# A change to a kernel

A Trainium2 kernel in Tile. Each change is traced through the code before it is run; then its result is given, and at the end why.

## The inputs

From the reference program:

~~~python
kernel_name = 'mk_xattn_ffn_d1_seqx_r4_3b9cda'
~~~

The reference program's inputs, by name, type and shape:

~~~text
x: float32 [8, 256, 512]
ctx_2048: float32 [8, 256, 512]
mask_Bx1x2048_fk1: float32 [8, 1, 512]
L0_xattn_Wq: float32 [256, 256]
L0_xattn_bq: float32 [256]
L0_xattn_Wk: float32 [256, 256]
L0_xattn_bk: float32 [256]
L0_xattn_Wv: float32 [256, 256]
L0_xattn_bv: float32 [256]
L0_ffn_router_w: float32 [8, 512]
L0_ffn_shared_gate: float32 [352, 512]
L0_ffn_shared_up: float32 [352, 512]
L0_ffn_shared_down: float32 [512, 352]
L0_ffn_w_gate: float32 [8, 352, 512]
L0_ffn_w_up: float32 [8, 352, 512]
L0_ffn_w_down: float32 [8, 512, 352]
~~~

## The kernel

This version passes the check below. Parts that the changes do not touch are left out, as marked.

~~~python
from collections import deque
from contextlib import ExitStack
# ... lines 3 to 12 stand in the diff
PSUM = bass.MemoryType.PSUM
P = 128
B, C, T = 8, 256, 512
HEADS, HD = 16, 16
E, I = 8, 352
NKC = T // P
ICH = [(0, 128), (128, 128), (256, 96)]
BIG = 1.0e6
# ... lines 21 to 26 stand in the diff
    tc: tile.TileContext,
    x: bass.AP,
    src: bass.AP,
    mask: bass.AP,
    Wq: bass.AP,
    bq: bass.AP,
    Wk: bass.AP,
    bk: bass.AP,
    Wv: bass.AP,
    bv: bass.AP,
    router_w: bass.AP,
    shared_gate: bass.AP,
    shared_up: bass.AP,
    shared_down: bass.AP,
    w_gate: bass.AP,
    w_up: bass.AP,
    w_down: bass.AP,
    out: bass.AP,
):
    nc = tc.nc
    ctx.enter_context(tc.manual_schedule())
    def pool(name, bufs, **kw):
        return ctx.enter_context(tc.tile_pool(name=name, bufs=bufs, **kw))
    const = pool("const", 1)
    wts = pool("wts", 1)
    one = pool("one", 1)
# ... lines 53 to 59 stand in the diff
    turn = [0]
    def evacuate(dst, ps):
        turn[0] ^= 1
        if turn[0]:
            nc.vector.tensor_copy(dst, ps)
        else:
            nc.scalar.copy(dst, ps)
    S = {}
    def load_batch(b, queues=None):
        q1, q2 = queues or (nc.sync, nc.sync)
        xt = two.tile([P, 2, T], F32, tag="x", name=f"x{b}")
        q1.dma_start(out=xt, in_=x[b].rearrange("(h p) t -> p h t", p=P))
        mb = one.tile([P, T], F32, tag="mb", name=f"mb{b}")
        q2.dma_start(out=mb, in_=mask[b, 0].partition_broadcast(P))
        ct = one.tile([P, 2, T], F32, tag="ctx", name=f"ctx{b}")
# ... lines 75 to 81 stand in the diff
    load_batch(0, (nc.sync, nc.scalar))
    wk_nat, wv_nat = load_square(Wk), load_square(Wv)
    ident = const.tile([P, P], F32, name="ident")
# ... lines 85 to 91 stand in the diff
        for a in range(2):
            row = NG * side + 2 * a
            nc.scalar.dma_start(out=bnat[row : row + 2, :, a, :], in_=by_group[a])
    alpha = const.tile([P, 2, 2, NG // 2], F32, name="alpha")
    beta = const.tile([P, 2, 2], F32, name="beta")
    mine = const.tile([P, 2], F32, name="mine")
    pt = ps_m.tile([P, 2, 2, NG // 2], F32, tag="mm", name="pt")
    nc.tensor.transpose(
        pt.rearrange("p s a c -> p (s a c)"), bnat.rearrange("r j a d -> r (j a d)"), ident[: 2 * NG, : 2 * NG]
    )
    nc.vector.tensor_scalar(alpha[:, 0], pt[:, 0], 0.25, None, ALU.mult)
    nc.vector.tensor_copy(alpha[:, 1], pt[:, 1])
    for a in range(2):
        r = HD * (1 - a)
        R0, R1, R2 = (rowis[:, r + i : r + i + 1] for i in range(3))
        nc.vector.tensor_reduce(mine[:, a : a + 1], rowis[:, HD * a : HD * a + HD], AX.X, ALU.add)
        nc.vector.tensor_scalar(beta[:, 0, a : a + 1], R0, -BIG, None, ALU.mult)
        nc.vector.tensor_add(beta[:, 1, a : a + 1], R0, R1)
        for R, big in ((R1, -BIG), (R0, BIG)):
            nc.vector.scalar_tensor_tensor(
                alpha[:, 0, a], R.to_broadcast([P, 2]), big, alpha[:, 0, a], ALU.mult, ALU.add
            )
        nc.vector.tensor_sub(alpha[:, 1, a], alpha[:, 1, a], R1.to_broadcast([P, 2]))
        nc.vector.tensor_add(beta[:, 1, a : a + 1], beta[:, 1, a : a + 1], R2)
    mhalf = const.tile([P, 1], F32, name="mhalf")
    nc.gpsimd.memset(mhalf, -0.5)
# ... lines 118 to 129 stand in the diff
    def turn_square(nat):
        pt = ps_m.tile([P, 2, 2, P], F32, tag="mm", name="pt")
        for kc in range(2):
            for oh in range(2):
                nc.tensor.transpose(pt[:, kc, oh, :], nat[:, oh, kc * P : (kc + 1) * P], ident)
        return pt.rearrange("p k o c -> p k (o c)")
    guT = wts.tile([P, E, 2, NKC, I], BF16, name="guT")
    dT = wts.tile([P, E, 3, T], BF16, name="dT")
# ... lines 138 to 144 stand in the diff
            nc.tensor.transpose(pt[:, kc, :], nat[:, kc * P : (kc + 1) * P], ident[:E, :E])
        nc.vector.tensor_copy(sguT[:, 1, :, I:], pt)
# ... lines 147 to 153 stand in the diff
                for kc in range(NKC):
                    nc.tensor.transpose(pt[:, kc, :n], nat[:n, kc * P : (kc + 1) * P], ident[:n, :n])
# ... lines 156 to 162 stand in the diff
                for ic, (i0, n) in enumerate(ICH):
                    nc.tensor.transpose(pt[:n, ic, :], nat[:, i0 : i0 + n], ident)
                cols = slice(hc * P, (hc + 1) * P)
                evacuate(dst[:, 0:2, cols], pt[:, 0:2, :])
                evacuate(dst[: ICH[2][1], 2, cols], pt[: ICH[2][1], 2, :])
            return go
        def of(gate, up, down, gu, d):
            for m, W in ((0, gate), (1, up)):
                for ic in range(3):
                    yield lambda W=W, m=m, ic=ic: up_rows(W, gu[:, m], ic)
            for hc in range(NKC):
                yield lambda hc=hc: down_rows(down, d, hc)
        todo = []
        for ex in [None] + list(range(E)):
            if ex is None:
                todo += of(shared_gate, shared_up, shared_down, sguT, sdT)
            else:
                todo += of(w_gate[ex], w_up[ex], w_down[ex], guT[:, ex], dT[:, ex])
        ahead = deque()
        def one_more():
            while todo and len(ahead) < 3:
                ahead.append(todo.pop(0)())
            ahead.popleft()()
        return [(0.5, one_more)] * len(todo)
    def norm_stats(row):
        mv = four.tile([P, 2], F32, tag="mv", name="mv")
        st = two.tile([P, 6], F32, tag="st", name="st")
        nc.vector.bn_stats(st, row)
        nc.vector.bn_aggr(mv, st)
        ve = two.tile([P, 1], F32, tag="ve", name="ve")
        nc.vector.tensor_scalar(ve, mv[:, 1:2], EPS, None, ALU.add)
# ... lines 194 to 196 left out
    def mask_context(b):
        s = S[b]
        for i in range(2):
            nc.gpsimd.tensor_mul(s["ctx"][:, i, :], s["ctx"][:, i, :], s["mb"])
    def start_stats(b, i):
        s = S[b]
        s["stats", i] = norm_stats(s["x"][:, i, :])
    def start_norm(b, engine):
        s = S[b]
        s["xm"] = xm = one.tile([P, 2, T], F32, tag="xm", name=f"xm{b}")
        for i in range(2):
            mv, rs = s["stats", i]
            nc.vector.tensor_scalar(xm[:, i, :], s["x"][:, i, :], mv[:, 0:1], rs, ALU.subtract, ALU.mult)
        for i in range(2):
            engine.tensor_mul(xm[:, i, :], xm[:, i, :], s["mb"])
    def project_v(b, only=None):
        if only in (None, 0):
            V = two.tile([P, 4, HEADS // 2, 3, HD], F32, tag="V", name=f"V{b}")
            nc.gpsimd.memset(V[:, :, :, 1, :].rearrange("p s h d -> p (s h) d"), 1.0)
            S[b]["V"] = V
        V = S[b]["V"]
        ct = S[b]["ctx"]
        by_pair = lambda t: t.rearrange("p (h o d) -> p o h d", o=2, d=HD)
        for sc in range(4) if only is None else [only]:
            ps = ps_m.tile([P, C], F32, tag="mm", name="psv")
            for kc in range(2):
                nc.tensor.matmul(
                    ps, ct[:, kc, sc * P : (sc + 1) * P], WvT[:, kc, :], start=(kc == 0), stop=(kc == 1)
                )
            for odd in range(2):
                nc.vector.scalar_tensor_tensor(
                    V[:, sc, :, 2 * odd, :],
                    by_pair(bvb)[:, odd], mcol[:, b * 4 + sc : b * 4 + sc + 1], by_pair(ps)[:, odd],
                    ALU.mult, ALU.add,
# ... lines 231 to 241 stand in the diff
                )
                EXTRA[G + a, side] = t
    def project_qk(G, side):
        b, g = divmod(G, NG)
        W, rhs = ((WqT, S[b]["xm"]), (WkT, S[b]["ctx"]))[side]
        ps = ps_m.tile([P, T], F32, tag="mm", name="psk" if side else "psq")
        for kc in range(2):
            nc.tensor.matmul(
                ps, W[:, kc, g // 2].rearrange("p j a d -> p (j a d)"), rhs[:, kc, :],
                start=(kc == 0), stop=(kc == 1),
            )
        for a in range(2):
            t = four.tile([P, T], F32, tag="qk"[side], name=f"{'qk'[side]}{G + a}")
            nc.vector.scalar_tensor_tensor(
                t, ps, mine[:, a : a + 1], EXTRA.pop((G + a, side)), ALU.mult, ALU.add
            )
            QK.setdefault(G + a, []).append(t)
    def row_max(G, tci, half, tag="s1"):
        q, k = QK[G]
        ps = ps_s.tile([P, 2, T], F32, tag=tag, name=tag)
        for jj in range(2):
            r = slice(32 * (2 * half + jj), 32 * (2 * half + jj) + 32)
            nc.tensor.matmul(ps[:, jj, :], q[r, tci * P : (tci + 1) * P], k[r, :], start=True, stop=True)
        c0 = 64 * half + HD * (1 - G % 2) + 2
        nc.vector.reduce_max(NM[G % 2][:, tci, c0 : c0 + 33 : 32], ps, axis=AX.X)
    def take_max(G):
        q, _ = QK[G]
        ps = ps_m.tile([P, T], F32, tag="mm", name="psn")
        for tci in range(NSTEP):
            nc.tensor.transpose(ps[:, tci * P : (tci + 1) * P], NM[G % 2][:, tci, :], ident)
        nc.vector.tensor_sub(q, q, ps)
    ET = {}
    def exp_scores(G, sc, half):
        q, k = QK[G]
        if (G, sc) not in ET:
            ET[G, sc] = {}
        ps = ps_s.tile([P, 2, T], F32, tag="s2", name="s2")
        for jj in range(2):
            r = slice(32 * (2 * half + jj), 32 * (2 * half + jj) + 32)
            nc.tensor.matmul(ps[:, jj, :], k[r, sc * P : (sc + 1) * P], q[r, :], start=True, stop=True)
        e = three.tile([P, 2, T], F32, tag="e", name="e")
        nc.scalar.activation(e, ps, AF.Exp)
        ET[G, sc][half] = e
    AVT = {}
    def attend(G, sc):
        b, g = divmod(G, NG)
        V = S[b]["V"]
        if sc == 0:
            AVT[G] = ps_av.tile([P, T], F32, tag="av", name="av")
        et = ET.pop((G, sc))
# ... lines 292 to 300 left out
    def divide_copy(G):
        u = one.tile([P, T], F32, tag="u", name=f"u{G}")
        nc.scalar.copy(u, AVT.pop(G))
        UT[G] = u
    OT = {}
    def divide(G):
        b, g = divmod(G, NG)
        u = UT.pop(G)
        ps = ps_m.tile([P, NSTEP, P], F32, tag="mm", name="psd")
        for tci in range(NSTEP):
            nc.tensor.transpose(ps[:, tci, :], u[:, tci * P : (tci + 1) * P], ident)
        if g % 2 == 0:
            OT[b, g // 2] = one.tile([P, NSTEP, 2, 4, HD], F32, tag="O", name=f"O{G}")
        blocks = ps.rearrange("p c (h k d) -> p (c h) k d", k=4, d=HD)
        rd = two.tile([P, 2 * NSTEP, 2, 1], F32, tag="rd16", name="rd")
        nc.vector.reciprocal(rd[:, :, :, 0], blocks[:, :, 1:3, 0])
        m = mcol[:, 4 * b : 4 * b + 4].rearrange("p (c o) -> p c o", o=1)
        by_c = rd.rearrange("p (c h) o x -> p c (h o x)", h=2)
        nc.vector.tensor_mul(by_c, by_c, m.to_broadcast([P, NSTEP, 4]))
        for o in range(2):
            nc.vector.tensor_mul(
                OT[b, g // 2][:, :, g % 2, o::2, :],
                ps.rearrange("p c (h k d) -> p c h k d", k=4, d=HD)[:, :, :, 3 * o, :],
                rd.rearrange("p (c h) o x -> p c h o x", h=2)[:, :, :, o, :].to_broadcast([P, NSTEP, 2, HD]),
            )
    def residual(b, tt):
        s = S[b]
        ps = ps_m.tile([P, T], F32, tag="mm", name="psx")
# ... lines 329 to 335 stand in the diff
        S[b]["tstats", tt] = norm_stats(S[b]["acc", tt])
    def token_norm(b, tt):
        s = S[b]
        acc = s["acc", tt]
        mv, rs = s.pop(("tstats", tt))
        xn = one.tile([P, T], F32, tag="rd", name="xn")
# ... lines 342 to 361 stand in the diff
        def logits():
            ps = ps_m.tile([P, 2, E], F32, tag="mm", name="psr")
            for tt in range(2):
                nc.tensor.transpose(ps[:, tt, :], S[b]["logT"][:, tt * P : (tt + 1) * P], ident[:E, :E])
            t["w"] = sm("w")
            nc.vector.tensor_copy(t["w"], ps)
        def shift():
            w, m = t["w"], sm("m", 1)
            nc.vector.reduce_max(m[:, :, 0], w, axis=AX.X)
            nc.vector.tensor_sub(w, w, wide(m))
            nc.scalar.activation(w, w, AF.Exp)
        def weights():
            w, m = t["w"], sm("m", 1)
            nc.vector.reduce_sum(m[:, :, 0], w, axis=AX.X)
            nc.vector.reciprocal(m, m)
            nc.vector.tensor_mul(w, w, wide(m))
# ... lines 378 to 384 stand in the diff
        def first(i):
            first, hit = sm("first", 1), t[i]
            nc.vector.reduce_max(first[:, :, 0], hit, axis=AX.X)
            nc.vector.tensor_tensor(hit, hit, wide(first), ALU.is_equal)
            if i == 0:
                t["left"] = sm("left")
# ... lines 391 to 405 stand in the diff
        def product(ps, m, ic, more=0):
            i0, n = ICH[ic]
            n += more
            xT = get()
            for kc in range(NKC):
                nc.tensor.matmul(
                    ps, gu[:, m, kc, i0 : i0 + n], xT[:, kc, :], start=(kc == 0), stop=(kc == NKC - 1)
                )
        def whole(m):
            t[m] = ps_m.tile([P, 2, C], F32, tag="mm", name="pg" if m == 0 else "pu")
        def gate():
            th = two.tile([P, 2, C], F32, tag="th", name="th")
# ... lines 418 to 424 stand in the diff
            if m == 0:
                t["gu"] = ps_m.tile([P, 2, C], F32, tag="mm", name="pgu")
            product(t["gu"][:n, m, :], m, 2) if e is not None or m == 0 else product(t["gu"][: n + E, m, :], m, 2, E)
        def last():
            th = two.tile([P, C], F32, tag="th", name="th")
            nc.scalar.activation(th[:n, :], t["gu"][:n, 0, :], AF.Tanh, scale=0.5)
            nc.vector.scalar_tensor_tensor(hs[e][:n, 2, :], th[:n, :], 1.0, t["gu"][:n, 1, :], ALU.add, ALU.mult)
            if e is None:
                S[b]["logT"] = logT = one.tile([E, C], F32, tag="logT", name="logT")
                nc.scalar.copy(logT, t["gu"][n : n + E, 1, :])
        def part(m, ic, *more):
            def go():
                if ic == 0:
                    whole(m)
                product(t[m][:, ic, :], m, ic)
# ... lines 440 to 448 stand in the diff
        ps = ps_m.tile([P, T], F32, tag="mm", name="psy")
        for ic, (i0, n) in enumerate(ICH):
            nc.tensor.matmul(
                ps, h[:n, ic, tt * P : (tt + 1) * P], d[:n, ic, :], start=(ic == 0), stop=(ic == 2)
            )
        acc = s["acc", tt]
        scale = 0.5 if e is None else s["comb"][:, tt, e : e + 1]
        nc.vector.scalar_tensor_tensor(acc, ps, scale, acc, ALU.mult, ALU.add)
    def ffn_units(b):
        hs = {}
        def gu_of(e):
            if e is None:
                return gate_up(lambda: S[b]["xT"], sguT, F32, "s", hs, e, b)
            return gate_up(lambda: S[b]["xTb"], guT[:, e], BF16, "", hs, e, b)
        def down_of(e):
            d = sdT if e is None else dT[:, e]
            cost = 2.6 if e is None else 0.66
# ... lines 466 to 501 stand in the diff
            for a in range(2):
                by_row = pt[:, kc, :].rearrange("p (c a j d) -> p c a j d", c=2, a=2, j=4)[:, :, a]
                at = dst[:, kc, :, :, a, :]
                if scale == 1.0:
                    nc.scalar.copy(at, by_row)
                else:
                    nc.scalar.mul(at, by_row, scale)
# ... lines 509 to 515 stand in the diff
    nc.tensor.transpose(pt, mnat, ident[: B * 4, : B * 4])
# ... lines 517 to 522 stand in the diff
        if r % 2 == 1 and r < 8:
            project_v(0, r // 2)
        if r == 7:
            take_max(0)
        if r == 0:
# ... lines 528 to 588 stand in the diff
                    mask_context(b + 1)
                if g == 1 and h in (2, 3) and b + 1 < B:
                    start_stats(b + 1, h - 2)
                if g == 1 and h == 5 and b + 1 < B:
# ... lines 593 to 616 stand in the diff
    "L0_ffn_router_w", "L0_ffn_shared_gate", "L0_ffn_shared_up", "L0_ffn_shared_down",
    "L0_ffn_w_gate", "L0_ffn_w_up", "L0_ffn_w_down",
]
_OUTS = [((B, C, T), "float32")]
def kernel(**inputs):
    import numpy as _np
    import concourse.bacc as _bacc
    import concourse.tile as _tile
    from concourse import mybir as _mybir
    from concourse.bass_utils import run_bass_kernel_spmd as _run
    nc = _bacc.Bacc("TRN2", target_bir_lowering=False, num_devices=1)
    arrays, args = {}, []
    for name in _INS:
        a = _np.ascontiguousarray(inputs[name])
        arrays[f"in_{name}_dram"] = a
        args.append(nc.dram_tensor(f"in_{name}_dram", a.shape, _mybir.dt.from_np(a.dtype), kind="ExternalInput").ap())
    for i, (shape, dtype) in enumerate(_OUTS):
        dt = _mybir.dt.from_np(_np.dtype(dtype))
        args.append(nc.dram_tensor(f"out_{i}_dram", shape, dt, kind="ExternalOutput").ap())
# ... lines 636 to 640 left out
~~~

## The check

Each version is built for the chip and then run in the instruction-level simulator with its race detector on. The run must end, and the outputs must be finite and agree with the reference within bounds. A version can fail by a data race, a semaphore race, a deadlock, NaN or inf, wrong values, a read of memory that it has not written, or a refusal by the build. The simulator fills memory that was never written with NaN and refuses most reads of bytes that still belong to an earlier tile. Tile gives a tile its slot at its first write; tiles of one tag take their slots in the order in which the code first writes them, while other ready work may be reordered; a deadlock over slots is found when the kernel is built.

## Change 1, to the kernel above

~~~diff
--- before.py
+++ after.py
@@ -3,10 +3,11 @@
 import concourse.bass as bass
 import concourse.tile as tile
 from concourse import mybir
-from concourse.masks import make_identity
+from concourse.masks import make_identity, make_upper_triangular
 from concourse._compat import with_exitstack
 F32 = mybir.dt.float32
 BF16 = mybir.dt.bfloat16
+I32 = mybir.dt.int32
 AF = mybir.ActivationFunctionType
 ALU = mybir.AluOpType
 AX = mybir.AxisListType
@@ -21,6 +22,9 @@
 EPS = 1e-5
 NG = 4
 NSTEP = 4
+NB = B - 1
+ROWS = 2 * NB * P
+NT = 2 * 2 * NB + E - 1
 @with_exitstack
 def xattn_ffn_kernel(
     ctx: ExitStack,
@@ -53,7 +57,8 @@
     two = pool("two", 2)
     three = pool("three", 3)
     four = pool("four", 4)
-    seven = pool("seven", 7)
+    six = pool("six", 6)
+    dram = pool("dram", 1, space=bass.MemoryType.DRAM)
     ps_s = pool("ps_s", 1, space=PSUM)
     ps_av = pool("ps_av", 1, space=PSUM)
     ps_m = pool("ps_m", 3, space=PSUM)
@@ -75,7 +80,7 @@
         q1.dma_start(out=ct, in_=src[b].rearrange("(h p) t -> p h t", p=P))
         S[b] = {"x": xt, "mb": mb, "ctx": ct}
     def load_square(W):
-        nat = seven.tile([P, 2, C], F32, tag="acc", name="wnat")
+        nat = six.tile([P, 2, C], F32, tag="acc", name="wnat")
         nc.scalar.dma_start(out=nat, in_=W.rearrange("(o p) c -> p o c", p=P))
         return nat
     wq_nat = load_square(Wq)
@@ -85,7 +90,7 @@
     make_identity(nc, ident)
     rowis = const.tile([P, 32], F32, name="rowis")
     nc.vector.tensor_reduce(rowis, ident.rearrange("p (j r) -> p r j", j=4), AX.X, ALU.add)
-    bnat = seven.tile([2 * NG, 4, 2, HD], F32, tag="acc", name="bnat")
+    bnat = six.tile([2 * NG, 4, 2, HD], F32, tag="acc", name="bnat")
     nc.vector.memset(bnat, 0.0)
     for side, bias in enumerate((bq, bk)):
         by_group = bias.rearrange("(c a j d) -> a c j d", a=2, j=4, d=HD)
@@ -118,12 +123,37 @@
     rank = const.tile([P, E], F32, name="rank")
     for e in range(E):
         nc.gpsimd.memset(rank[:, e : e + 1], float(E - e))
+    identb = const.tile([P, P], BF16, name="identb")
+    nc.gpsimd.tensor_copy(identb, ident)
+    before = const.tile([P, P], BF16, name="before")
+    make_upper_triangular(nc, before, 1.0, diag=False)
+    onesb = const.tile([P, P], BF16, name="onesb")
+    nc.gpsimd.memset(onesb, 1.0)
+    base0 = const.tile([P, E], F32, name="base0")
+    upto = const.tile([P, E, E], F32, name="upto")
+    nc.gpsimd.memset(upto, 0.0)
+    for e in range(E):
+        nc.gpsimd.memset(base0[:, e : e + 1], float(ROWS * e))
+        nc.gpsimd.memset(upto[:, e, : e + 1], 1.0)
+    tv = const.tile([P, NT], F32, name="tv")
+    nc.gpsimd.iota(tv, [[1, NT]], channel_multiplier=0, allow_small_or_imprecise_dtypes=True)
+    HIT = const.tile([P, NB, 2, 2, E], F32, name="HIT")
+    POS = const.tile([P, NB, 2, 2], F32, name="POS")
+    WT = const.tile([P, NB, 2, 2], F32, name="WT")
+    HZ = []
+    for i in range(2):
+        hz = const.tile([P, 3 * P], BF16, name=f"hz{i}")
+        nc.gpsimd.memset(hz[:, I:], 0.0)
+        HZ.append(hz)
     bvb = const.tile([P, C], F32, name="bvb")
     NM = []
     for i in range(2):
         nm = const.tile([P, NSTEP, P], F32, name=f"nm{i}")
         nc.gpsimd.memset(nm, 0.0)
         NM.append(nm)
+    xs = dram.tile([E * ROWS, T], BF16, name="xs")
+    ys = dram.tile([NT * P, T], F32, name="ys")
+    ACC = [[dram.tile([P, T], F32, name=f"accd{b}_{tt}") for tt in range(2)] for b in range(NB)]
     WqT = wts.tile([P, 2, 2, 4, 2, HD], F32, name="WqT")
     WkT = wts.tile([P, 2, 2, 4, 2, HD], F32, name="WkT")
     WvT = wts.tile([P, 2, C], F32, name="WvT")
@@ -138,7 +168,7 @@
     sguT = wts.tile([P, 2, NKC, I + E], F32, name="sguT")
     sdT = wts.tile([P, 3, T], F32, name="sdT")
     def load_router():
-        nat = seven.tile([E, T], F32, tag="acc", name="wnat")
+        nat = six.tile([E, T], F32, tag="acc", name="wnat")
         nc.sync.dma_start(out=nat, in_=router_w)
         pt = ps_m.tile([P, NKC, E], F32, tag="mm", name="pt")
         for kc in range(NKC):
@@ -147,7 +177,7 @@
     def weight_thunks():
         def up_rows(W, dst, ic):
             i0, n = ICH[ic]
-            nat = seven.tile([P, T], F32, tag="acc", name="wnat")
+            nat = six.tile([P, T], F32, tag="acc", name="wnat")
             nc.sync.dma_start(out=nat[:n, :], in_=W[i0 : i0 + n, :])
             def go():
                 pt = ps_m.tile([P, NKC, P], F32, tag="mm", name="pt")
@@ -156,7 +186,7 @@
                 evacuate(dst[:, :, i0 : i0 + n], pt[:, :, :n])
             return go
         def down_rows(W, dst, hc):
-            nat = seven.tile([P, I], F32, tag="acc", name="wnat")
+            nat = six.tile([P, I], F32, tag="acc", name="wnat")
             nc.sync.dma_start(out=nat, in_=W[hc * P : (hc + 1) * P, :])
             def go():
                 pt = ps_m.tile([P, 3, P], F32, tag="mm", name="pt")
@@ -231,11 +261,11 @@
                 )
     QK = {}
     EXTRA = {}
-    def extra_rows(G, engine):
+    def extra_rows(G, side, engine):
         b, g = divmod(G, NG)
-        for side in range(2):
+        if True:
             for a in range(2):
-                t = two.tile([P, T], F32, tag=f"extra{side}", name=f"extra{side}_{G + a}")
+                t = three.tile([P, T], F32, tag="extra", name=f"extra{side}_{G + a}")
                 engine.tensor_scalar(
                     t, S[b]["mb"], alpha[:, side, a, g // 2 : g // 2 + 1], beta[:, side, a : a + 1],
                     ALU.mult, ALU.add,
@@ -329,7 +359,7 @@
         O = OT.pop((b, tt)).rearrange("p c g j d -> p c (g j d)")
         for tci in range(NSTEP):
             nc.tensor.transpose(ps[:, tci * P : (tci + 1) * P], O[:, tci, :], ident)
-        acc = seven.tile([P, T], F32, tag="acc", name=f"acc{b}_{tt}")
+        acc = six.tile([P, T], F32, tag="acc", name=f"acc{b}_{tt}")
         nc.vector.tensor_add(acc, s["x"][:, tt, :], ps)
         s["acc", tt] = acc
     def token_stats(b, tt):
@@ -342,20 +372,30 @@
         nc.vector.tensor_scalar(xn, acc, mv[:, 0:1], rs, ALU.subtract, ALU.mult)
         nc.gpsimd.tensor_add(acc, acc, xn)
         s["xn", tt] = xn
+    LATE = {}
+    def late(tag):
+        if tag not in LATE:
+            LATE[tag] = one.tile([P, 4, T], BF16, tag=tag, name="late_" + tag)
+        return LATE[tag]
     def turn_tokens(b, tt):
         s = S[b]
         xn = s.pop(("xn", tt))
         if tt == 0:
-            s["xT"] = two.tile([P, NKC, C], F32, tag="xT", name=f"xT{b}")
-            s["xTb"] = two.tile([P, NKC, C], BF16, tag="xTb", name=f"xTb{b}")
+            s["xT"] = one.tile([P, NKC, C], F32, tag="xT", name=f"xT{b}")
+            if b >= NB:
+                s["xTb"] = late("xm")[:, 0:2, :].rearrange("p a (k c) -> p (a k) c", c=C)
         ps = ps_m.tile([P, NKC, P], F32, tag="mm", name="pst")
         for kc in range(NKC):
             nc.tensor.transpose(ps[:, kc, :], xn[:, kc * P : (kc + 1) * P], ident)
         cols = slice(tt * P, (tt + 1) * P)
         nc.scalar.copy(s["xT"][:, :, cols], ps)
-        nc.gpsimd.tensor_copy(s["xTb"][:, :, cols], s["xT"][:, :, cols])
+        if b >= NB:
+            nc.gpsimd.tensor_copy(s["xTb"][:, :, cols], s["xT"][:, :, cols])
+        else:
+            s["xnb", tt] = two.tile([P, T], BF16, tag="xnb", name="xnb")
+            nc.gpsimd.tensor_copy(s["xnb", tt], xn)
     def route(b):
-        sm = lambda nm, n=E: two.tile([P, 2, n], F32, tag="r_" + nm, name=nm)
+        sm = lambda nm, n=E: one.tile([P, 2, n], F32, tag="r_" + nm, name=nm)
         wide = lambda t: t.to_broadcast([P, 2, E])
         rank2 = rank.rearrange("p (o e) -> p o e", o=1).to_broadcast([P, 2, E])
         t = {}
@@ -378,7 +418,7 @@
         def pick(i):
             left = t["w"] if i == 0 else t["left"]
             best = sm("best", 1)
-            t[i] = hit = sm(f"hit{i}")
+            t[i] = hit = HIT[:, b, i] if b < NB else sm(f"hit{i}")
             nc.vector.reduce_max(best[:, :, 0], left, axis=AX.X)
             nc.vector.tensor_tensor(hit, left, wide(best), ALU.is_equal)
             nc.vector.tensor_mul(hit, hit, rank2)
@@ -391,15 +431,205 @@
                 nc.vector.scalar_tensor_tensor(t["left"], hit, -2.0, t["w"], ALU.mult, ALU.add)
         def combine():
             nc.vector.tensor_add(t[0], t[0], t[1])
-            comb16 = two.tile([P, 2, E], BF16, tag="r_comb16", name="comb16")
+            comb16 = one.tile([P, 2, E], BF16, tag="r_comb16", name="comb16")
             nc.vector.tensor_mul(comb16, t["w"], t[0])
             comb = sm("comb")
             nc.vector.tensor_scalar(comb, comb16, 0.5, None, ALU.mult)
             S[b]["comb"] = comb
+        def of_choice(x):
+            return x.rearrange("p (o t) e -> p o t e", o=1).to_broadcast([P, 2, 2, E])
+        def share():
+            w16 = one.tile([P, 2, E], BF16, tag="r_comb16", name="comb16")
+            nc.vector.tensor_copy(w16, t["w"])
+            part = one.tile([P, 2, 2, E], F32, tag="r_part", name="part")
+            nc.vector.scalar_tensor_tensor(part, HIT[:, b], 0.5, of_choice(w16), ALU.mult, ALU.mult)
+            nc.vector.reduce_sum(WT[:, b], part, axis=AX.X)
+            t["h16"] = h16 = one.tile([P, 2, E], BF16, tag="r_h16", name="h16")
+            nc.vector.tensor_add(h16, t[0], t[1])
+        def count():
+            h16 = t["h16"]
+            ps = ps_m.tile([P, 3, E], F32, tag="mm", name="psc")
+            nc.tensor.matmul(ps[:, 0], before, h16[:, 0], start=True, stop=True)
+            nc.tensor.matmul(ps[:, 1], before, h16[:, 1], start=True, stop=False)
+            nc.tensor.matmul(ps[:, 1], onesb, h16[:, 0], start=False, stop=True)
+            nc.tensor.matmul(ps[:, 2], onesb, h16[:, 0], start=True, stop=False)
+            nc.tensor.matmul(ps[:, 2], onesb, h16[:, 1], start=False, stop=True)
+            start = NEXT[0]
+            t["row"] = row = sm("row")
+            nc.vector.tensor_tensor(
+                row, ps[:, 0:2], start.rearrange("p (o e) -> p o e", o=1).to_broadcast([P, 2, E]), ALU.add
+            )
+            NEXT[0] = two.tile([P, E], F32, tag="r_next", name="next")
+            nc.vector.tensor_add(NEXT[0], start, ps[:, 2])
+        def place():
+            part = one.tile([P, 2, 2, E], F32, tag="r_part", name="part")
+            nc.vector.tensor_mul(part, HIT[:, b], of_choice(t["row"]))
+            nc.vector.reduce_sum(POS[:, b], part, axis=AX.X)
+            at = two.tile([P, 2, 2], I32, tag="r_at", name="at")
+            nc.vector.tensor_copy(at, POS[:, b])
+            for tt in range(2):
+                for i in range(2):
+                    nc.gpsimd.indirect_dma_start(
+                        xs[:, :], bass.IndirectOffsetOnAxis(ap=at[:, i, tt : tt + 1], axis=0),
+                        S[b]["xnb", tt][:, :], None,
+                    )
         return [
             (0.15, logits), (0.0, shift), (0.0, weights), (0.0, lambda: pick(0)), (0.0, lambda: first(0)),
-            (0.0, lambda: pick(1)), (0.0, lambda: first(1)), (0.0, combine),
-        ]
+            (0.0, lambda: pick(1)), (0.0, lambda: first(1)),
+        ] + ([(0.0, share), (0.4, count), (0.0, place)] if b < NB else [(0.0, combine)])
+    NEXT = [base0]
+    M = {}
+    def expert_map():
+        sm = lambda nm, n: one.tile([P] + n, F32, tag="m_" + nm, name=nm)
+        t = {}
+        row8 = lambda x: x.rearrange("p (o e) -> p o e", o=1)
+        col = lambda x: x.rearrange("p (n o) -> p n o", o=1)
+        def tiles():
+            n = t["n"] = sm("n", [E])
+            nc.vector.tensor_sub(n, NEXT[0], base0)
+            full = sm("wide", [E, 2 * NB])
+            thr = row8(tv[:, : 2 * NB]).to_broadcast([P, E, 2 * NB])
+            nc.vector.tensor_scalar(n, n, 1.0 / P, None, ALU.mult)
+            nc.vector.tensor_tensor(full, col(n).to_broadcast([P, E, 2 * NB]), thr, ALU.is_gt)
+            nc.vector.reduce_sum(n, full, axis=AX.X)
+        def ends():
+            part = sm("part", [E, E])
+            nc.vector.tensor_mul(part, upto, row8(t["n"]).to_broadcast([P, E, E]))
+            t["end"] = end = sm("end", [E])
+            nc.vector.reduce_sum(end, part, axis=AX.X)
+            t["shift"] = shift = sm("shift", [E])
+            nc.vector.tensor_sub(shift, end, t["n"])
+            nc.vector.scalar_tensor_tensor(shift, shift, float(P), base0, ALU.mult, ALU.subtract)
+        def experts():
+            t["past"] = past = sm("wide", [NT, E - 1])
+            nc.vector.tensor_tensor(
+                past, row8(t["end"][:, : E - 1]).to_broadcast([P, NT, E - 1]),
+                col(tv).to_broadcast([P, NT, E - 1]), ALU.is_le,
+            )
+            e = sm("e", [NT])
+            nc.vector.reduce_sum(e, past, axis=AX.X)
+            M["e"] = ei = one.tile([P, NT], I32, tag="m_ei", name="ei")
+            nc.vector.tensor_copy(ei, e)
+        def rows():
+            step = sm("step", [E - 1])
+            nc.vector.tensor_sub(step, t["shift"][:, 1:], t["shift"][:, : E - 1])
+            past = t["past"]
+            nc.vector.tensor_mul(past, past, row8(step).to_broadcast([P, NT, E - 1]))
+            r = sm("r", [NT])
+            nc.vector.reduce_sum(r, past, axis=AX.X)
+            nc.vector.scalar_tensor_tensor(r, tv, float(P), r, ALU.mult, ALU.subtract)
+            M["row"] = ri = one.tile([P, NT], I32, tag="m_ri", name="ri")
+            nc.vector.tensor_scalar(ri, r, float((E * ROWS) - P), None, ALU.min)
+        def back():
+            flat = "p b i t -> p (b i t)"
+            part = sm("wide", [4 * NB, E])
+            nc.vector.tensor_mul(
+                part, HIT.rearrange("p b i t e -> p (b i t) e"), row8(t["shift"]).to_broadcast([P, 4 * NB, E])
+            )
+            y = sm("y", [4 * NB])
+            nc.vector.reduce_sum(y, part, axis=AX.X)
+            M["y"] = yi = one.tile([P, NB, 2, 2], I32, tag="m_yi", name="yi")
+            nc.vector.tensor_add(yi.rearrange(flat), y, POS.rearrange(flat))
+        return [(0.0, f) for f in (tiles, ends, experts, rows, back)]
+    def expert_tiles():
+        X, XT, HT, TH, PY = {}, {}, {}, {}, {}
+        PIECE = 12
+        def ahead(t):
+            if t >= NT:
+                return
+            if t % PIECE == 0:
+                n = min(PIECE, NT - t)
+                _, rows = nc.values_load_multi_w_load_instructions(
+                    M["row"][0:1, t : t + n], engines=(mybir.EngineType.SP,), min_val=0, max_val=E * ROWS - P
+                )
+                M["rows"] = {**M.get("rows", {}), **{t + i: r for i, r in enumerate(rows)}}
+            X[t] = late("ctx")[:, t % 4, :]
+            nc.sync.dma_start(out=X[t], in_=xs[bass.ds(M["rows"].pop(t), P), :])
+        def turn(t):
+            if t == 0:
+                ahead(0), ahead(1)
+            ahead(t + 2)
+            if t % PIECE == 0:
+                n = min(PIECE, NT - t)
+                _, es = nc.values_load_multi_w_load_instructions(
+                    M["e"][0:1, t : t + n], engines=(mybir.EngineType.PE,), min_val=0, max_val=E - 1
+                )
+                M["es"] = {**M.get("es", {}), **{t + i: e for i, e in enumerate(es)}}
+            xg = X.pop(t)
+            ps = ps_m.tile([P, NKC, P], BF16, tag="mm", name="pxt")
+            for kc in range(NKC):
+                nc.tensor.transpose(ps[:, kc, :], xg[:, kc * P : (kc + 1) * P], identb)
+            XT[t] = late("xm")[:, 2 + t % 2, :].rearrange("p (k n) -> p k n", n=P)
+            nc.vector.tensor_copy(XT[t], ps)
+        def gate_up_of(t):
+            e = M["es"][t]
+            xT = XT.pop(t)
+            pg = ps_m.tile([P, I], F32, tag="mm", name="eg")
+            pu = ps_m.tile([P, I], F32, tag="mm", name="eu")
+            for kc in range(NKC):
+                for m, ps in ((0, pg), (1, pu)):
+                    nc.tensor.matmul(
+                        ps, xT[:, kc, :], guT[:, bass.ds(e, 1), m, kc, :].rearrange("p o i -> p (o i)"),
+                        start=(kc == 0), stop=(kc == NKC - 1),
+                    )
+            th = two.tile([P, I], F32, tag="th", name="eth")
+            nc.scalar.activation(th, pg, AF.Tanh, scale=0.5)
+            nc.vector.scalar_tensor_tensor(HZ[t % 2][:, :I], th, 1.0, pu, ALU.add, ALU.mult)
+        def turn_h(t):
+            ps = ps_m.tile([P, 3, P], BF16, tag="mm", name="pht")
+            for ic in range(3):
+                nc.tensor.transpose(ps[:, ic, :], HZ[t % 2][:, ic * P : (ic + 1) * P], identb)
+            HT[t] = two.tile([P, 3, P], BF16, tag="hT", name="hT")
+            nc.scalar.copy(HT[t], ps)
+        def down_of(t):
+            e = M["es"].pop(t)
+            ht = HT.pop(t)
+            ps = ps_m.tile([P, T], F32, tag="mm", name="ey")
+            for ic, (i0, n) in enumerate(ICH):
+                nc.tensor.matmul(
+                    ps, ht[:n, ic, :], dT[:n, bass.ds(e, 1), ic, :].rearrange("p o t -> p (o t)"),
+                    start=(ic == 0), stop=(ic == 2),
+                )
+            y = six.tile([P, T], F32, tag="acc", name="ey")
+            nc.scalar.copy(y, ps)
+            nc.sync.dma_start(out=ys[t * P : (t + 1) * P, :], in_=y)
+        todo = []
+        for t in range(NT + 2):
+            if t == 0:
+                todo.append((0.3, lambda: turn(0)))
+            if t < NT:
+                todo.append((1.3, lambda t=t: gate_up_of(t)))
+            if 1 <= t <= NT:
+                todo.append((0.2, lambda t=t: turn_h(t - 1)))
+            if t + 1 < NT:
+                todo.append((0.3, lambda t=t: turn(t + 1)))
+            if 1 <= t <= NT:
+                todo.append((0.7, lambda t=t: down_of(t - 1)))
+        return todo
+    def gather_back():
+        def fetch(b, tt):
+            a = six.tile([P, T], F32, tag="acc", name="back")
+            nc.sync.dma_start(out=a, in_=ACC[b][tt])
+            both = two.tile([P, 2, T], F32, tag="x", name="yg")
+            S[b]["back", tt] = a, both[:, 0, :], both[:, 1, :]
+            for g, i in ((both[:, 0, :], 0), (both[:, 1, :], 1)):
+                nc.gpsimd.indirect_dma_start(
+                    g, None, ys[:, :], bass.IndirectOffsetOnAxis(ap=M["y"][:, b, i, tt : tt + 1], axis=0)
+                )
+        def add(b, tt):
+            a, *gs = S[b].pop(("back", tt))
+            for i, g in enumerate(gs):
+                nc.vector.scalar_tensor_tensor(a, g, WT[:, b, i, tt : tt + 1], a, ALU.mult, ALU.add)
+            nc.sync.dma_start(out=out[b, tt * P : (tt + 1) * P, :], in_=a)
+        tiles = [(b, tt) for b in range(NB) for tt in range(2)]
+        todo = [lambda: fetch(*tiles[0])]
+        for this, nxt in zip(tiles, tiles[1:] + [None]):
+            def go(this=this, nxt=nxt):
+                if nxt:
+                    fetch(*nxt)
+                add(*this)
+            todo.append(go)
+        return [(0.0, f) for f in todo]
     def gate_up(get, gu, dt, tag, hs, e, b):
         t = {}
         unit = 0.44 if dt == BF16 else 1.72
@@ -418,7 +648,6 @@
             nc.scalar.activation(th, t[0], AF.Tanh, scale=0.5)
             t["th"] = th
         def first():
-            hs[e] = two.tile([P, 3, C], dt, tag="h" + tag, name="h", bufs=1 if dt == F32 else 2)
             nc.vector.scalar_tensor_tensor(hs[e][:, 0:2, :], t["th"], 1.0, t[1], ALU.add, ALU.mult)
         n = ICH[2][1]
         def rest(m):
@@ -440,9 +669,12 @@
                 for f in more:
                     f()
             return unit, go
+        def begin():
+            hs[e] = two.tile([P, 3, C], dt, tag="h" + tag, name="h", bufs=1 if dt == F32 else 2)
+            rest(0)
         return [
+            (unit, begin), (unit, lambda: (rest(1), last())),
             part(0, 0), part(0, 1, gate), part(1, 0), part(1, 1, first),
-            (unit, lambda: rest(0)), (unit, lambda: (rest(1), last())),
         ]
     def down(b, h, d, e, tt):
         s = S[b]
@@ -466,36 +698,49 @@
             return [(cost, lambda tt=tt: down(b, hs[e], d, e, tt)) for tt in range(2)]
         def store(tt):
             nc.sync.dma_start(out=out[b, tt * P : (tt + 1) * P, :], in_=S[b]["acc", tt])
+        def keep(tt):
+            nc.sync.dma_start(out=ACC[b][tt], in_=S[b]["acc", tt])
+        short = deque(route(b))
+        def mixed(parts):
+            todo = []
+            for i, part in enumerate(parts):
+                todo.append(part)
+                if i >= 1:
+                    for _ in range(2 if i >= 2 else 1):
+                        if short:
+                            todo.append(short.popleft())
+            return todo + list(short)
+        if b < NB:
+            d = down_of(None)
+            return mixed(gu_of(None) + [(d[tt][0], lambda tt=tt: (d[tt][1](), keep(tt))) for tt in range(2)])
         units = [None] + list(range(E))
-        some, short = gu_of(None) + down_of(None) + gu_of(0) + gu_of(1), route(b)
-        todo = []
-        for i, part in enumerate(some):
-            todo.append(part)
-            if 6 <= i < 6 + len(short):
-                todo.append(short[i - 6])
-        todo = [todo]
+        todo = mixed(gu_of(None) + down_of(None) + gu_of(0) + gu_of(1))
         for before, e in zip(units[1:], units[3:]):
-            todo.append(down_of(before) + gu_of(e))
-        todo.append(down_of(units[-2]))
+            todo += down_of(before) + gu_of(e)
+        todo += down_of(units[-2])
         last = down_of(units[-1])
-        todo[-1] += [
+        todo += [
             (last[tt][0], lambda tt=tt: (last[tt][1](), store(tt))) for tt in range(2)
         ]
         return todo
     last = B * NG
     LEAD = 2
-    queue = deque()
-    done = [0.0, 0.0]
-    def spend(us):
-        done[0] += us
-    def fill(until):
-        while queue and done[0] < until:
-            us, go = queue.popleft()
-            go()
-            done[0] += us
+    STEPS = 8 * NG
+    def fixed(g, h):
+        us = 1.3 + 0.45 + (1.8 if g % 2 == 0 and h in (2, 4) else 0) + (0.45 if g == 1 and h >= 4 else 0)
+        return us + (0.5 if h in (1, 6) or g % 2 == 0 and h in (4, 7) else 0)
+    def deal(plan, items, first, end):
+        room = [max(0.3, 3.5 - fixed(*divmod(n, 8))) for n in range(first, end)]
+        upto = [sum(room[: i + 1]) / sum(room) for i in range(len(room))]
+        total, us, n = sum(x for x, _ in items), 0.0, 0
+        for x, go in items:
+            us += x
+            while n + 1 < len(room) and us > upto[n] * total + 0.01:
+                n += 1
+            plan[first + n].append(go)
     for i in range(2):
         start_stats(0, i)
-    extra_rows(0, nc.vector)
+    extra_rows(0, 0, nc.vector)
     for nat, dst, scale in ((wq_nat, WqT, 0.25), (wk_nat, WkT, 1.0)):
         pt = turn_square(nat)
         for kc in range(2):
@@ -509,7 +754,7 @@
     nc.scalar.copy(WvT, turn_square(wv_nat))
     start_norm(0, nc.vector)
     mask_context(0)
-    mnat = seven.tile([B * 4, P], F32, tag="acc", name="mnat")
+    mnat = six.tile([B * 4, P], F32, tag="acc", name="mnat")
     nc.sync.dma_start(out=mnat, in_=mask.rearrange("b o (c p) -> (b o c) p", p=P))
     mcol = const.tile([P, B * 4], F32, name="mcol")
     pt = ps_m.tile([P, B * 4], F32, tag="mm", name="pt")
@@ -517,6 +762,7 @@
     nc.vector.tensor_copy(mcol, pt)
     nc.sync.dma_start(out=bvb, in_=bv.partition_broadcast(P))
     project_qk(0, 0)
+    extra_rows(0, 1, nc.vector)
     project_qk(0, 1)
     for r in range(8 + LEAD):
         row_max(r // 8, r % 8 // 2, r % 2, ("s1", "s2")[r % 2])
@@ -528,61 +774,58 @@
             load_router()
     weights = weight_thunks()
     PER = len(weights) // (E + 1)
-    EARLY = 5
-    FIXED = 8 * (1.0 + 0.45) + 0.5 + 1.8 + 0.5 + 0.45 + 0.5
+    TURNED = [(30, 0, 0)] + [(2, 0, 8)] * 5 + [(2, 0, 3), (5, 0, 0)]
+    KEPT = 3
+    behind = []
+    blank = two.tile([P, T], BF16, tag="xnb", name="blank")
+    nc.gpsimd.memset(blank, 0.0)
+    def clear(e):
+        nc.sync.dma_start(
+            out=xs[e * ROWS : (e + 1) * ROWS, :].rearrange("(n p) t -> p n t", p=P),
+            in_=blank.rearrange("p (o t) -> p o t", o=1).to_broadcast([P, ROWS // P, T]),
+        )
     for b in range(B):
+        plan = [[] for _ in range(STEPS)]
         if b == 0:
-            queue.extend(weights[: EARLY * PER])
-        else:
-            units = ffn_units(b - 1)
-            if b == 1:
-                for i in range(EARLY, E + 1):
-                    at = i - 4
-                    units[at] = units[at] + weights[i * PER : (i + 1) * PER]
-            for u in units:
-                queue.extend(u)
-        held = list(queue)
-        total = sum(us for us, _ in held) + NG * FIXED
-        if b > 0:
-            queue.clear()
-        done[0] = 0.0
+            deal(plan, [(1.0, lambda e=e: clear(e)) for e in range(E)], 8, STEPS)
+        own = [[weights.pop(0) for _ in range(n)] for n in TURNED[b]]
+        deal(plan, own[0], 0, STEPS if b == 0 else 7)
+        if 0 < b < B - 1:
+            deal(plan, ffn_units(b - 1), 7, 22)
+            deal(plan, own[2], 23, STEPS)
+        elif b == B - 1:
+            deal(plan, ffn_units(b - 1), 7, 15)
+            deal(plan, expert_map(), 14, 17)
+            tiles = expert_tiles()
+            behind = tiles[-4 * KEPT :]
+            deal(plan, tiles[: -4 * KEPT], 17, STEPS)
         for g in range(NG):
             G = NG * b + g
             for h in range(8):
-                n = 8 * g + h
                 st, half = divmod(h, 2)
                 R = 8 * (G + 1) + h + LEAD
                 if R // 8 < last:
                     row_max(R // 8, (R % 8) // 2, R % 2)
                 exp_scores(G, st, 1 - half)
-                spend(1.0)
                 if h == 8 - LEAD and G + 1 < last:
                     take_max(G + 1)
-                    spend(0.5)
                 if half == 0 and st > 0:
                     attend(G, st - 1)
-                    spend(0.9)
                 if G > 0:
                     pb, pg = divmod(G - 1, NG)
                     if h == 0:
                         attend(G - 1, NSTEP - 1)
                         divide_copy(G - 1)
-                        spend(0.9)
                     elif h == 1:
                         divide(G - 1)
-                        spend(0.5)
                     elif h == 4 and pg % 2 == 1:
                         residual(pb, pg // 2)
-                        spend(0.5)
                     elif h == 5 and pg % 2 == 1:
                         token_stats(pb, pg // 2)
                     elif h == 6 and pg % 2 == 1:
                         token_norm(pb, pg // 2)
                     elif h == 7 and pg % 2 == 1:
                         turn_tokens(pb, pg // 2)
-                        spend(0.5)
-                        if pg == 3:
-                            queue.extend(held)
                 if g == 0 and h == 5 and b + 1 < B:
                     load_batch(b + 1)
                 if g == 1 and h == 0 and b + 1 < B:
@@ -593,24 +836,34 @@
                     start_norm(b + 1, nc.gpsimd)
                 if g == 1 and h >= 4 and b + 1 < B:
                     project_v(b + 1, h - 4)
-                    spend(0.45)
-                if g % 2 == 0 and h == 0 and G + 2 < last:
-                    extra_rows(G + 2, nc.gpsimd)
-                if g % 2 == 0 and h in (2, 3) and G + 2 < last:
-                    project_qk(G + 2, h - 2)
-                    spend(1.8)
-                fill(total * (n + 1) / (8 * NG))
-        fill(1e9)
+                if g % 2 == 0 and h in (0, 2) and G + 2 < last:
+                    extra_rows(G + 2, h // 2, nc.gpsimd)
+                if g % 2 == 0 and h in (2, 4) and G + 2 < last:
+                    project_qk(G + 2, h // 2 - 1)
+                for go in plan[8 * g + h]:
+                    go()
+    behind = deque(go for _, go in behind)
+    def some(n):
+        for _ in range(min(n, len(behind))):
+            behind.popleft()()
     attend(last - 1, NSTEP - 1)
     divide_copy(last - 1)
+    some(3)
     divide(last - 1)
+    some(3)
     residual(B - 1, 1)
     token_stats(B - 1, 1)
+    some(3)
     token_norm(B - 1, 1)
+    some(99)
     turn_tokens(B - 1, 1)
-    for u in ffn_units(B - 1):
-        for _, go in u:
-            go()
+    back = deque(gather_back())
+    for us, go in ffn_units(B - 1):
+        go()
+        if us > 0.3 and back:
+            back.popleft()[1]()
+    for _, go in back:
+        go()
 _INS = [
     "x", "ctx_2048", "mask_Bx1x2048_fk1",
     "L0_xattn_Wq", "L0_xattn_bq", "L0_xattn_Wk", "L0_xattn_bk", "L0_xattn_Wv", "L0_xattn_bv",
~~~

### Trace

1. The hunks in order.
- Imports: `make_upper_triangular`, `I32`. Constants: `NB = 7`, `ROWS = 1792`, `NT = 35`.
- Pools: `seven` becomes `six` for tag `acc`; a DRAM pool is added.
- New const tiles: `identb`, `before`, `onesb`, `base0`, `upto`, `tv`, `HIT`, `POS`, `WT`, `HZ`. New DRAM tiles: `xs`, `ys`, `ACC`.
- `extra_rows` is split by side, on one tag `extra` of three slots instead of 2+2.
- `xT` drops to one slot. `xTb` exists only for batch 7, inside `late("xm")`. `xnb` is new.
- `route` gains `share`, `count`, `place`.
- New functions: `expert_map`, `expert_tiles`, `gather_back`.
- `gate_up` runs its short chunk first; `ffn_units` gains `mixed` and `keep`.
- `deal` replaces the queue; `project_qk` side 1 moves to h=4; the tail is new.

2. Capacities. A token picks two distinct experts, so one expert gets at most 7·256 = 1792 = `ROWS` rows. Assignments number 3584 = 28 tiles, and partial tiles add at most 7, giving 35 = `NT`. `E * ROWS` = 14336 rows in `xs`. Both constants hold for any routing.

3. `count`. `before` with `diag=False` is 1 for k<m, and `lhsT.T @ rhs` gives the number of earlier tokens. Half 1 adds `onesb` over half 0. Do the start flags hurt in one bank? The groups run one after another: `ps[:, 0]` is complete before the next start clears bits, and clearing bits leaves data, as the Trainium skill's PSUM page says. Each vector op then takes a single PSUM input. `NEXT[0]` advances by `ps[:, 2]`, the whole batch. The positions are right.

4. `place`. `at` is int32 [P, 2, 2]; the index `at[:, i, tt : tt + 1]` is [P, 1]. Indices within one scatter are unique, since each (token, expert) has its own rank. Data is `S[b]["xnb", tt]`, written in `turn_tokens` by gpsimd. The eight `clear` calls run in batch 0, steps 8 to 31, the first scatter in batch 1 after step 7, and `xs` is a Tile tile, so write-after-write is tracked. Every row is then zero or token data.

5. `expert_map` by hand. With n=130: 130/128 > 0 and > 1, so 2 tiles. `end` is the cumulative count; `shift = (end-n)*128 - base0`. `experts` counts ends <= t over the first 7. `rows` sums the steps to `shift[e] - shift[0]`, with `shift[0] = 0`, so row = 128t - shift[e], which is base0 plus the offset. Spare tiles fall under expert 7 and are capped by `ALU.min` at 14208. `back` gives POS + shift[e]. The tag `m_wide` goes full, past, part; `past` is last read in `rows`, before `back` writes. No stale read.

6. When does the map run? Batch 7 deals `ffn_units(6)` into steps 7 to 14 and then `expert_map` from 14. All its costs are zero, so all five land in `plan[14]`, behind the route items. Tiles start at 17. Weights: 30+5·10+5+5 = 90 = 9·10, the last five in steps 0 to 6 of batch 7, so `guT` and `dT` are full before the dynamic reads.

7. Expert tiles. `late("ctx")` is 4·512·2 = 4096 B, equal to the ctx tile; ctx7 is last read by `project_qk(30, 1)` at step 4. xm7 is last read at step 2. `XT` takes quarters 2 and 3, `xTb` quarters 0 and 1. The bf16 transposes write bf16 PSUM with even unit-step runs. `HZ[:, I:]` was zeroed, so chunk 2's transpose reads written data; `ht[:n]` stops at 96, matching `dT`. `pg` and `pu` are separate banks. Registers: es for t=12 load while 10 and 11 may remain, about 14 live on PE. The page gives no limit for that.

8. `xnb`, `xT` lifetimes. `turn_tokens(b,0)` runs at step 23; `ffn_units(b-1)` ends by step 21. So the single `xT` and the two `xnb` slots are free. `blank` leaves one slot for `xnb` of batch 0 half 0, and its clears end in batch 0.

9. `acc` with six. Steps 0 to 6: acc(b-1,0), acc(b-1,1), three weights: 5. Step 20: acc(b-1,0), acc(b-1,1), acc(b,0), two weights ahead: 5. Tail: acc(7,0), acc(7,1), two `back` tiles, at most two unfinished `ey`. Each `ey` is released by its own store. It fits.

10. `extra` with three slots. At h=0 two tiles of side 0 are written. At h=2 the code calls `extra_rows(G + 2, 1, ...)` before `project_qk(G + 2, 0)`, so four tiles are wanted. Does this lock? The fourth write is on gpsimd and waits for the vector `scalar_tensor_tensor` that reads the first. That one needs psq from PE, `xm` and side 0's extra, and what gpsimd writes of these is all issued earlier. Nothing after the blocked gpsimd write is needed, and vector holds nothing between that waits on it. Other ready work may go ahead, so no cycle appears. In the prologue, where both sides run on vector, `extra_rows(0, 1, nc.vector)` stands after `project_qk(0, 0)`, which avoids a same-queue cycle. The remaining doubt is whether `manual_schedule` lets vector pass the blocked write.

11. Moved reads. Extra side 1 at h=2 and K projection at h=4 read `mb` and `ctx` of batch b before `load_batch(b + 1)` at h=5. For g=2 they read the next batch, ready since g=1.

12. `gate_up` reorder. `begin` allocates `hs[e]`, `rest(0)` the `gu` bank, and `last` writes chunk 2 and `logT`. `mixed` puts `logits` after part index 1, which is `last`. One `mm` bank is held between units, out of three. `combine` is queued before `down(0)`.

13. Space in bytes: wts 93440; const 9952; one about 24450; two about 34700; three 18432; four about 16640; six 12288. The sum is about 209900 against about 212,800. Small hidden tiles would have to exceed about 2,900 bytes to break it.

14. Gather. `yg` uses tag `x` after `residual(7, 1)`; fetch of the next precedes add of this, two live. All 35 `ys` tiles are written, `some(99)` before the first fetch. `WT` is half the bf16 weight, as `comb` was.

15. Weighing. The arithmetic, bounds and lifetimes close. The riskiest new access is the fourth `extra` write, closed by the cross-engine reader in `project_qk(G + 2, h // 2 - 1)`; behind it come the tight space and the unseen register limits. A pass is expected, with a slot deadlock as the main alternative.

Verdict before the run: it passes the check (chance of passing: 74 in 100).

### Result

The version passed the check. It also gave the right result on a Trainium2 chip.

## Why change 1 passed

A near version produced NaN or inf:

~~~text
NonfiniteError: xs_188 has 34816 nan elements, 53.125%
~~~

From that version to this one:

~~~diff
--- before.py
+++ after.py
@@ -778,6 +778,15 @@
     KEPT = 3
     behind = []
+    blank = two.tile([P, T], BF16, tag="xnb", name="blank")
+    nc.gpsimd.memset(blank, 0.0)
+    def clear(e):
+        nc.sync.dma_start(
+            out=xs[e * ROWS : (e + 1) * ROWS, :].rearrange("(n p) t -> p n t", p=P),
+            in_=blank.rearrange("p (o t) -> p o t", o=1).to_broadcast([P, ROWS // P, T]),
+        )
     for b in range(B):
         plan = [[] for _ in range(STEPS)]
+        if b == 0:
+            deal(plan, [(1.0, lambda e=e: clear(e)) for e in range(E)], 8, STEPS)
         own = [[weights.pop(0) for _ in range(n)] for n in TURNED[b]]
         deal(plan, own[0], 0, STEPS if b == 0 else 7)
~~~

An expert tile is read whole, `xs[bass.ds(M["rows"].pop(t), P), :]`, 128 rows, while `place` scatters only as many rows as the expert was given. A count that is not a multiple of 128, or a spare tile under expert 7, therefore reads rows no scatter touched.

The eight `clear(e)` calls keep this right. Each writes 14·128 = 1792 rows, together all 14336 rows of `xs`. They are dealt into batch 0 from step 8, before the first scatter in batch 1, and Tile orders the overlapping writes.

The near version lacks `blank`, `clear` and their `deal`. Its message fits a tile load: 34816 / 0.53125 = 65536 = 128·512 elements, and 34816 / 512 = 68 whole rows, so 60 rows had been written. Which tile it was is not printed.

The deciding rule is the checker's, stated with the check: memory never written holds NaN. The Trainium skill does not say what those rows would hold on a chip. They belong to no gathered row, but they pass through `nc.tensor.transpose`, and the Trainium skill does not say whether a NaN there spreads to other rows. A chip run without the clears: not run.

The trace in hindsight. Step 4 decided it: it counts eight clears in steps 8 to 31 ahead of the first scatter and concludes "Every row is then zero or token data". The recounts hold: 28 + 7 = 35 tiles, 14336 rows, cap 14208, 90 weight thunks, about 209900 of about 212,800 bytes. Step 15 ranked the fourth `extra` write as riskiest; the near version shows the partly filled expert tile was at least as exposed. The passing build settles three doubts: slot order with three `extra` buffers, space, and the roughly 14 live PE registers. Step 9's "at most two unfinished `ey`" and step 13's totals for the pools with small tiles were estimates.

To carry over. When rows are scattered into a DRAM buffer by run-time counts and read back in fixed 128-row tiles, check that something writes every row of the buffer before the scatter, including the tail of each region and any spare tile.
